# A change to a kernel

A Trainium2 kernel in raw Bass. Each change is traced through the code before it is run; then its result is given, and at the end why.

## The inputs

The reference program's inputs, by name, type and shape:

~~~text
x: float32 [8, 64, 128, 128]
L0_conv_ds_w3: float32 [4, 64, 64, 3, 3]
L0_conv_ds_b3: float32 [4, 64]
L0_conv_ds_w1: float32 [4, 64, 64]
L0_conv_ds_b1: float32 [4, 64]
L0_conv_kg_w1: float32 [8, 16]
L0_conv_kg_b1: float32 [8]
L0_conv_kg_w2: float32 [144, 8]
L0_conv_kg_b2: float32 [144]
L0_conv_lk_filter: float32 [16, 16, 13, 13]
L0_conv_fus_w: float32 [64, 64]
L0_conv_fus_b: float32 [64]
L0_conv_fin_w: float32 [64, 64]
L0_conv_fin_b: float32 [64]
L1_conv_w3: float32 [64, 64, 3, 3]
L1_conv_b3: float32 [64]
L1_conv_w5: float32 [64, 64, 5, 5]
L1_conv_b5: float32 [64]
L1_conv_wr: float32 [64, 10, 1, 1]
L1_conv_br: float32 [64]
~~~

## The kernel

This version passes the check below. Parts that the changes do not touch are left out, as marked.

~~~python
from contextlib import ExitStack
import numpy as np
import concourse.bass as bass
from concourse import mybir
F32 = mybir.dt.float32
F32R = mybir.dt.float32r
ALU = mybir.AluOpType
ACT = mybir.ActivationFunctionType
AX = mybir.AxisListType
P = 128
B, C, H, W = 8, 64, 128, 128
ATT = 16
NI = C - ATT
LK = 13
LEVELS = 4
EPS = 1e-5
NPAIR = H // 2
NPB, NCB = 7, 4
DYN = [(pb, cb) for pb in (2, 3, 4) for cb in (1, 2)]
ND = len(DYN)
NSTAT = NPB * NCB - ND
# ... lines 22 to 28 left out
class Steps:
# ... lines 30 to 33 left out
    def done(self, ins):
        ins.then_inc(self.sem, 1)
# ... lines 36 to 39 left out
    def at(self, eng, image, n):
        eng.wait_ge(self.sem, self.per * image + n)
def conv_kernel(nc, x, w3t, w1t, w1, b3, b1, kgw1t, kgb1, kgw2, kgb2, lkt, fus, fusb, fint, finb,
# ... lines 43 to 49 left out
    with ExitStack() as ctx:
# ... lines 51 to 63 left out
        ps_all = psum("ps_all", [P, 8, 512])
        ps_main, ps_q = ps_all[:, 0:2, :], ps_all[:, 2:4, :]
        ps_stat, ps_chain, ps_edge = (ps_all[:, k, :] for k in range(4, 7))
# ... lines 67 to 80 left out
        b1a = mb("b1a", [P, LEVELS])
# ... lines 82 to 109 left out
        def alone(eng):
            eng.sem_inc(passed, 1)
        def product(pe, o, wh, wl, xh, xl, first, last):
            pe.matmul(o, wh, xh, start=first, stop=False, skip_group_check=True)
            pe.matmul(o, wh, xl, start=False, stop=False, skip_group_check=True)
            return pe.matmul(o, wl, xh, start=False, stop=last, skip_group_check=True)
        def large_filter(pe, o, fh, fl, p0, np_, nq, between):
            tiles = [(pb, cb) for pb in range(NPB) for cb in range(NCB) if (pb, cb) not in DYN] + DYN
            for k, (pb, cb) in enumerate(tiles):
                if k in between:
                    between[k]()
                v = (slice(None), slice(p0 + pb, p0 + pb + np_), slice(cb, cb + nq))
                mm = product(pe, o, lk_h[:, pb, cb, :], lk_l[:, pb, cb, :], fh[v], fl[v],
                             k == 0, k == len(tiles) - 1)
            return mm
# ... lines 125 to 143 left out
        DSTEPS = 6
# ... lines 145 to 159 left out
        def group_mean_pe(pe, steps, image, s_avg):
            steps.at(pe, image, 1)
            pe.matmul(ps_gs[:, 0:1], gav[:, :], small[:, 0:1], start=True, stop=True,
                      skip_group_check=True).then_inc(s_avg, 1)
        def group_var_pe(pe, steps, image, s_avg):
            steps.at(pe, image, 4)
            pe.matmul(ps_gs[:, 1:2], gav[:, :], small[:, 3:4], start=True, stop=True,
                      skip_group_check=True).then_inc(s_avg, 1)
        def group_stats_act(act, steps, image, s_root):
            steps.at(act, image, 5)
            act.activation(small[:, 5:6], small[:, 4:5], ACT.Sqrt).then_inc(s_root, 1)
        def chain_pooled(pe, image, parts, s_sum, s_chain):
            if s_sum is not None:
                s_sum.at(pe, image, s_sum.per)
            k = 0
            for lv, n in parts:
                mm = pe.matmul(ps_chain[0:ATT, k:k + n], w1a[:, lv, :], rsum[:, k:k + n], start=(k == 0),
                               stop=True, skip_group_check=True)
                k += n
            mm.then_inc(s_chain, 1)
        def chain_hidden(pe, image, n, nparts, s_pooled, s_chain):
            pe.wait_ge(s_pooled, nparts * (image + 1))
            alone(pe)
            pe.matmul(ps_chain[0:ATT // 2, 8:8 + n], kg1[:, :], pooled[:, 0:n], start=True, stop=True,
                      skip_group_check=True).then_inc(s_chain, 1)
        def chain_taps(pe, image, n, s_hdn, s_chain):
            pe.wait_ge(s_hdn, image + 1)
            for t in range(9):
                mm = pe.matmul(ps_chain[:, 16 + n * t:16 + n * t + n], kg2[:, t, :], hdn[:, 0:n],
                               start=(t == 0), stop=True, skip_group_check=True)
            mm.then_inc(s_chain, 1)
        def chain_pooled_dve(dve, image, parts, s_pooled, s_chain):
            dve.wait_ge(s_chain, 3 * image + 1)
            k = 0
            for lv, n in parts:
                side = SIDE.get(lv, H)
                dve.tensor_scalar(pooled[:, k:k + n], ps_chain[0:ATT, k:k + n], 1.0 / (side * side),
                                  b1a[0:ATT, lv:lv + 1], ALU.mult, ALU.add).then_inc(s_pooled, 1)
                k += n
        def chain_taps_dve(dve, image, n, s_chain, s_ker):
            dve.wait_ge(s_chain, 3 * image + 3)
            dve.tensor_tensor(kerr[:, 0:n, :], ps_chain[:, 16:16 + 9 * n].rearrange("p (t k) -> p k t", k=n),
                              kb2[:, :].unsqueeze(1).to_broadcast([P, n, 9]), ALU.add).then_inc(s_ker, 1)
        def chain_act(act, image, n, s_chain, s_hdn):
            act.wait_ge(s_chain, 3 * image + 2)
            act.activation(hdn[:, 0:n], ps_chain[0:ATT // 2, 8:8 + n], ACT.Gelu, bias=kb1[:, 0:1]).then_inc(s_hdn, 1)
# ... lines 206 to 227 left out
        with ExitStack() as st:
# ... lines 229 to 231 left out
            NB1, NQ1 = N1 // 2, S1 // 4
# ... lines 233 to 240 left out
            fh = sb("fh1", [P, N1 + 6, NQ1 + 4], F32R, stack=st)
            fl = sb("fl1", [P, N1 + 6, NQ1 + 4], F32R, stack=st)
            z1 = sb("z1", [P, N1, S1], stack=st)
            lh = sb("lh1", [P, 512], F32R, stack=st)
            ll = sb("ll1", [P, 512], F32R, stack=st)
# ... lines 246 to 280 left out
            for r in range(2):
                hp = slice(r * C, r * C + C)
# ... lines 283 to 288 left out
            for q in range(8):
                sp16 = slice(q * ATT, q * ATT + ATT)
                loads += [(fus_r[:, q, :], fus[:, 0:ATT])]
                late += [(kg2[:, :, sp16], kgw2)]
                late_act += [(b1a[sp16, :], b1t[0:ATT, :]), (kb2[sp16, :], kgb2)]
# ... lines 294 to 316 left out
            a_p = s1("a_p")
            a_b = s1("a_b")
            a_g = s1("a_g")
            g_h = s1("g_h")
            NA_G = 3 + 8
            NA_N, NA_P = 7, 13
            NX = 8
# ... lines 324 to 329 stand in the diff
            bn_done = s1("bn_done")
            pl_done = s1("pl_done")
            p_acc = s1("p_acc")
            p2_done = s1("p2_done")
            halo = s1("halo")
            stats = Steps(s1("stats"), GSTEPS + 4)
            avg, root = s1("avg"), s1("root")
# ... lines 337 to 341 left out
            qful, qfree = s1("qful"), s1("qfree")
            r_h = s1("r_h")
            r_l = s1("r_l")
            f_h = s1("f_h")
            sums = Steps(s1("sums"), 1)
            pooled_s, chain, hdn_s, ker_s = s1("pooled"), s1("chain"), s1("hdn"), s1("ker")
            dyn = Steps(s1("dyn"), DSTEPS)
            lk_f = s1("lk_f")
            l_h = s1("l_h")
            l_l = s1("l_l")
            zst = s1("zst")
            ps_lk = ps_edge
# ... lines 354 to 357 left out
            with nc.Block() as block:
                @block.sync
                def _(sp):
                    sp.sem_inc(bn_done, 4)
                    sp.sem_inc(pl_done, 2)
                    for h in range(2):
                        sp.sem_inc(xc_full[h], 64)
# ... lines 365 to 371 stand in the diff
                            sp.wait_ge(bn_done, 2 * (NX * i + 2 * t + h + 1))
                            sp.wait_ge(pl_done, NX * i + 2 * t + h + 1)
                            for r in range(2):
                                sp.dma_start(xc[r * C:r * C + C, h, :, :],
                                             x[i, :, bass.ds(t * 16 + (8 * h + r * (H // 2)), 8), :]
                                             ).then_inc(xc_full[h], 16)
# ... lines 378 to 388 left out
                    def prep_second():
                        load_pair(1, 0)
                        sp.wait_ge(s_zero, 2)
                        with nc.allow_non_contiguous_dma(reason="small weight layouts"):
# ... lines 393 to 397 left out
                            for r in range(2):
                                hp = slice(r * C, r * C + C)
                                sp.dma_start(wrs[hp, :], wr).then_inc(l1_e, 16)
                                for k, v in enumerate((c3b, c5b, br)):
# ... lines 402 to 415 left out
                    def store(i):
                        sp.wait_ge(qfree, 2 + Q * (i + 1))
# ... lines 418 to 431 left out
                def _(pool):
# ... lines 433 to 446 left out
                    def norm(i):
                        for k, (r0, r1) in enumerate(pieces):
# ... lines 449 to 451 left out
                    def body(i, last, first=False):
                        pool.wait_ge(n_l, NCH * (i + 1))
                        alone(pool)
                        for k in range(NCH):
                            pool.wait_ge(r_h, NCH * i + k + 1)
                            r = slice(8 * k, 8 * k + 8)
# ... lines 458 to 489 left out
                    for t in (fh, fl):
# ... lines 491 to 497 left out
                def _(act):
                    def norm(i, k):
                        r0, r1 = pieces[k]
                        act.wait_ge(n_f, NCH * i + k + 1)
                        act.activation(nview(nh, r0, r1), pl1[:, r0:r1, :], ACT.Identity).then_inc(n_h, 1)
                    def filter_high(dr, dc):
                        q = slot(dr, dc) * ATT
                        act.activation(lk_h[:, :, :, q:q + ATT], lk_part(dr, dc), ACT.Identity).then_inc(s_hi, 1)
                    def output_high(m):
                        o = slice(m * P + C, m * P + P)
                        act.activation(ga_h[:, o], gar[:, :], ACT.Identity, scale=slm[:, m:m + 1]).then_inc(g_h, 1)
                    def filter_base(dr, dc):
                        q = slot(dr, dc) * ATT
                        act.activation(lk_base[:, :, q:q + ATT].rearrange("p (b c) m -> p b c m", c=2),
                                       lk_part(dr, dc)[:, 2:5, 1:3, :], ACT.Identity).then_inc(s_base, 1)
                    def body(i, last, first=False):
# ... lines 514 to 519 left out
                        for k in range(NCH):
                            act.wait_ge(main, NCH * i + k + 1)
                            act.wait_ge(r_l, NCH * i + k + 1)
                            act.activation(rf[:, k % 2, :], ps_main[:, k % 2, :], ACT.Relu,
                                           bias=b3p[:, 1:2], accum_out=rs[:, k:k + 1]).then_inc(mfree, 1)
# ... lines 525 to 527 left out
                        if first:
                            act.wait_ge(s_lks, 16 * 8)
                            for dr, dc in PIX:
                                filter_high(dr, dc)
                            for dr, dc in PIX:
                                filter_base(dr, dc)
                            act.wait_ge(a_p, NA_P)
# ... lines 535 to 556 stand in the diff
                        else:
                            steps.at(act, 0, NSTEP)
                            for blk in range(3):
                                for m in range(2):
                                    act.activation(tile5[:, blk, :, par(m)], c5[:, 2 * blk - m + 1, :, :],
                                                   ACT.Identity).then_inc(t5_d, 1)
                                    act.activation(col_w[:, :, blk, par(m)], cls[:, :, 2 * blk - m + 1, :],
                                                   ACT.Identity).then_inc(t5_d, 1)
                    def load_w3(k):
                        for r in range(2):
                            hp = slice(r * C, r * C + C)
# ... lines 568 to 587 left out
                def _(dve):
# ... lines 589 to 593 left out
                    def prep_rest(i):
# ... lines 595 to 604 left out
                        for hf, r0 in ((0, 0), (1, D1 + N1)):
                            hp = slice(hf * C, hf * C + C)
# ... lines 607 to 615 left out
                    def plain(i, k):
                        u = k if k < 3 else QL
                        dve.wait_ge(qful, Q * i + u + 1)
                        dve.tensor_copy(z1[:, 8 * k:8 * k + 8, :].rearrange("p a b -> p (a b)"),
                                        ps_q[:, u % 2, :]).then_inc(qfree, 1)
# ... lines 621 to 626 left out
                    def fused(r):
                        hp = slice(r * C, r * C + C)
                        dve.tensor_copy(idt[hp, :, r * C:r * C + C],
                                        ps_q[hp, 0, 0:LEVELS * C].rearrange("p (l o) -> p l o", o=C)).then_inc(s_cp, 1)
                    def identity_weights():
# ... lines 632 to 635 left out
                        dve.tensor_tensor(bz[:, :], ps_q[:, 1, 0:1], finb_s, ALU.add).then_inc(s_cp, 1)
# ... lines 637 to 651 left out
                    def output_weights(m):
                        o = slice(m * P + C, m * P + P)
# ... lines 654 to 656 left out
                    def step(ins):
                        steps.done(ins)
# ... lines 659 to 695 left out
                    def body(i, last, first=False):
# ... lines 697 to 719 left out
                        if first:
                            dve.wait_ge(a_s, 6)
                            dve.wait_ge(a_p, NA_P)
                            dve.wait_ge(s_late, NLATE)
                        sums.start(i)
                        sums.done(dve.tensor_reduce(rsum[:, 0:1], rs[:, :], AX.X, ALU.add))
# ... lines 726 to 749 stand in the diff
                            dve.wait_ge(s_lo, 8)
                            dve.wait_ge(s_base, 8)
                        dyn.start(i)
                        dynamic_tiles(dve, dyn, kerr[:, 0, :], lk_mid(lk_h), lk_mid(lk_l))
                        if not last:
                            dve.wait_ge(n_l, NCH * (i + 1))
                            alone(dve)
                            prep_rest(i + 1)
                        if first:
                            for m in range(8):
                                output_weights(m)
                        if last:
                            conv5_shift(2, 0)
# ... lines 763 to 770 stand in the diff
                            norm(i + 1, 1)
                        for p in range(4):
                            dve.wait_ge(qful, Q * i + QY + p + 1)
                            if p == 0:
                                dve.wait_ge(qfree, 2 + Q * i + QY)
                            dr, dc = PIX[2 * p]
                            v = z1[:, dr::2, :].rearrange("p n (q s) -> p n q s", s=4)[:, :, :, dc:dc + 2]
                            dve.tensor_tensor(v, v, ps_q[:, p % 2, :].rearrange("p (s n q) -> p n q s", s=2, q=NQ1),
                                              ALU.add).then_inc(qfree, 1)
# ... lines 780 to 809 left out
                def _(pe):
                    def plain(i, k):
                        u = k if k < 3 else QL
                        pe.wait_ge(r_l, 2 + NCH * i + k + 1)
                        pe.wait_ge(qfree, Q * i + u + 1)
                        v = (slice(None), slice(8 * k, 8 * k + 8), slice(2, 2 + S1))
                        product(pe, ps_q[:, u % 2, :].rearrange("p (r c) -> p r c", c=S1), idt_h[:, 0, :],
                                idt_l[:, 0, :], rh[v], rl[v], True, True).then_inc(qful, 1)
                    def body(i, last, first=False):
                        for k in range(NCH):
                            pe.wait_ge(n_l, NCH * i + k + 1)
                            pe.wait_ge(mfree, NCH * i + k + 1)
                            for t in range(9):
# ... lines 823 to 825 left out
                                mm = product(pe, ps_main[:, k % 2, :].rearrange("p (r c) -> p r c", c=S1),
                                             w3h[:, 0, t, :], w3l[:, 0, t, :], vh, vl, t == 0, t == 8)
                            mm.then_inc(main, 1)
                        if first:
                            pe.wait_ge(s_cp, 9)
                        for k in range(3):
                            plain(i, k)
                        pe.wait_ge(r_l, 2 + NCH * (i + 1))
                        if first:
                            pe.wait_ge(s_late, NLATE)
# ... lines 836 to 866 stand in the diff
                            pe.wait_ge(qfree, Q * i + QY + p + 1)
                            for e in range(2):
# ... lines 869 to 874 stand in the diff
                            mm.then_inc(qful, 1)
                    pe.wait_ge(s_ld, NLD)
                    pe.matmul(ps_main[0:NI, 0, 0:P], fus_s[:, ATT:C], fin_s, start=True, stop=True)
                    pe.matmul(ps_main[:, 0, P:P + C], fus_r, fin_s[:, 0, :], start=True,
                              stop=True, skip_group_check=True).then_inc(s_mm, 1)
                    pe.wait_ge(s_cp, 2)
                    for lv in range(LEVELS):
                        pe.matmul(ps_q[:, 0, lv * C:lv * C + C], w1i[:, lv, :, :], gti[:, 0, :],
                                  start=(lv == 0), stop=True, skip_group_check=True)
                    for lv in range(LEVELS):
                        pe.matmul(ps_q[:, 1, 0:1], gti, b1i[:, lv:lv + 1], start=(lv == 0), stop=False)
                    for lv in range(LEVELS):
                        mm = pe.matmul(ps_q[:, 1, 0:1], fin_s, fusb_s, start=False, stop=(lv == LEVELS - 1))
                    mm.then_inc(s_mm, 1)
# ... lines 889 to 896 left out
        G = 2
        NG = B // G
        with ExitStack() as st:
# ... lines 900 to 904 left out
            NQ = {lv: SIDE[lv] // 4 for lv in order}
# ... lines 906 to 911 left out
            TOP = {2: 0, 3: half[2] + 3}
# ... lines 913 to 915 left out
            fh = {lv: fjh[:, :, TOP[lv]:TOP[lv] + half[lv] + 6, 0:NQ[lv] + 4] for lv in order}
            fl = {lv: fjl[:, :, TOP[lv]:TOP[lv] + half[lv] + 6, 0:NQ[lv] + 4] for lv in order}
            z = {lv: sb(f"z{lv}", [P, 2, G, half[lv], SIDE[lv]], stack=st) for lv in order}
            KB = {lv: NB[lv] * NQ[lv] for lv in order}
            AT = {2: 0, 3: KB[2]}
            KJ = KB[2] + KB[3]
            lh = sb("lhj", [P, 2, G, KJ], F32R, stack=st)
            ll = sb("llj", [P, 2, G, KJ], F32R, stack=st)
# ... lines 924 to 931 left out
            convs = [(3, None, ps_stat[:, 0:G * half[3] * SIDE[3]])] + [(2, j, ps_main[:, j, :]) for j in range(G)]
            relus = [(0, slice(j * 128, j * 128 + 128)) for j in range(G)] + [(1 - j, slice(0, 512)) for j in range(G)]
            rf_used = (0, 0, 0, G)
            QI, QY = 4, 4 + NI1
            Q = QY + 8
            ps_j = ps_edge[:, 0:G * NJ * NQ[2]].rearrange("p (g n q) -> p g n q", g=G, q=NQ[2])
            ps_lk = {lv: ps_j[:, :, TOP[lv]:TOP[lv] + half[lv], 0:NQ[lv]] for lv in order}
# ... lines 939 to 954 left out
            qful, qfree = s1("qful"), s1("qfree")
            f_h, f_z = s1("f_h"), s1("f_z")
            pooled_s, chain, hdn_s, ker_s = s1("pooled"), s1("chain"), s1("hdn"), s1("ker")
            dyn = Steps(s1("dyn"), NI1 * DSTEPS)
# ... lines 959 to 961 left out
            l_h = s1("l_h")
            l_l = s1("l_l")
# ... lines 964 to 971 left out
            with nc.Block() as block:
                @block.sync
                def _(sp):
                    sp.sem_inc(mfree, 2 * G)
                    sp.sem_inc(r_l, 2 * G)
                    sp.sem_inc(qfree, 2)
                    sp.sem_inc(l_l, 2)
                    sp.sem_inc(zst, 16)
                    sp.sem_inc(z_up, 1)
                    def halos(g):
                        for k, lv in enumerate(order):
# ... lines 983 to 1011 left out
                def _(pool):
# ... lines 1013 to 1016 left out
                    def norm(g):
                        for k, lv in enumerate(order):
# ... lines 1019 to 1022 left out
                    def body(g, last):
                        for k, (lv, j) in enumerate(items):
# ... lines 1025 to 1033 left out
                        pool.wait_ge(qfree, 2 + Q * g + 4)
                        alone(pool)
                        for lv in order:
                            n, q = half[lv], NQ[lv]
                            for t in (fh[lv], fl[lv]):
# ... lines 1039 to 1059 left out
                def _(act):
                    def norm(g):
                        for k, lv in enumerate(order):
                            act.wait_ge(halo[lv], 32 * G * (g + 1))
                            for j in range(G):
                                ins = act.activation(nview(nh, lv)[:, j], pl[lv][:, j, :, :], ACT.Identity)
                            ins.then_inc(n_h, 1)
                    def relu(g, k):
# ... lines 1068 to 1071 left out
                        src = ps_stat[:, c] if lv == 3 else ps_main[:, j, :]
                        act.activation(rf[:, b, c], src, ACT.Relu, bias=b3p[:, lv:lv + 1],
                                       accum_out=rsum[:, k:k + 1]).then_inc(mfree, 1)
                    def features(g, k):
                        lv = order[k]
                        n, q = NB[lv], NQ[lv]
                        for hf in range(2):
                            act.wait_ge(qful, Q * g + 2 * k + hf + 1)
                            p0 = 3 + n * hf
                            ps = ps_q[:, hf, 0:G * n * (q + 2)].rearrange("p (g n q) -> p g n q", g=G, q=q + 2)
                            act.activation(fh[lv][:, :, p0:p0 + n, 1:q + 2], ps[:, :, :, 0:q + 1], ACT.Identity,
                                           bias=b1a[:, lv:lv + 1]).then_inc(f_h, 1)
                    def filtered(g):
                        act.wait_ge(lk_f, g + 1)
                        for lv in order:
                            for hf in range(2):
                                act.activation(lh[:, hf, :, AT[lv]:AT[lv] + KB[lv]].rearrange(
                                    "p g (n q) -> p g n q", q=NQ[lv]), ps_lk[lv][:, :, NB[lv] * hf:NB[lv] * (hf + 1), :],
                                    ACT.Identity).then_inc(l_h, 1)
                    def body(g, prev):
# ... lines 1092 to 1101 left out
                        chain_act(act, g, NI1, chain, hdn_s)
# ... lines 1103 to 1111 left out
                def _(dve):
                    def edge_bias():
                        e_s.start(0)
                        def step(ins):
                            e_s.done(ins)
# ... lines 1117 to 1134 left out
                    def norm(g):
# ... lines 1136 to 1140 left out
                        for k, lv in enumerate(order):
# ... lines 1142 to 1153 left out
                    def features(g, k):
                        lv = order[k]
                        n, q = NB[lv], NQ[lv]
                        for hf in range(2):
                            dve.wait_ge(f_h, 4 * g + 2 * k + hf + 1)
                            p0 = 3 + n * hf
                            ps = ps_q[:, hf, 0:G * n * (q + 2)].rearrange("p (g n q) -> p g n q", g=G, q=q + 2)
                            v = fh[lv][:, :, p0:p0 + n, 1:q + 2].bitcast(F32)
                            for j in range(G):
                                ins = dve.scalar_tensor_tensor(fl[lv][:, j, p0:p0 + n, 1:q + 2],
                                                               ps[:, j, :, 0:q + 1], b1a[:, lv:lv + 1],
                                                               v[:, j], ALU.add, ALU.subtract)
                            ins.then_inc(qfree, 1)
                    def plain(g, k):
                        lv, j = items[k]
                        dve.wait_ge(qful, Q * g + QI + k + 1)
                        dve.tensor_copy(z[lv][:, g % 2, j, :, :].rearrange("p a b -> p (a b)"),
                                        ps_q[:, k % 2, 0:half[lv] * SIDE[lv]]).then_inc(qfree, 1)
                    def filtered(g):
                        dve.wait_ge(l_h, 4 * g + 4)
                        for lv in order:
                            for j in range(G):
                                o, v = (a[:, :, j, AT[lv]:AT[lv] + KB[lv]].rearrange("p h (n q) -> p h n q", q=NQ[lv])
                                        for a in (ll, lh))
                                dve.tensor_tensor(o, ps_lk[lv][:, j].rearrange("p (h n) q -> p h n q", h=2),
                                                  v.bitcast(F32), ALU.subtract).then_inc(l_l, 1)
                    def add_attention(g, p):
                        dr, dc = PIX[p]
                        dve.wait_ge(qful, Q * g + QY + p + 1)
                        if p == 0:
                            dve.wait_ge(qfree, 2 + Q * g + QY)
                        src = ps_q[:, p % 2, 0:G * KJ].rearrange("p (g k) -> p g k", g=G)
                        for lv in order:
                            v = z[lv][:, g % 2, :, dr::2, dc::4]
                            ins = dve.tensor_tensor(v, v, src[:, :, AT[lv]:AT[lv] + KB[lv]].rearrange(
                                "p g (n q) -> p g n q", q=NQ[lv]), ALU.add)
                        ins.then_inc(qfree, 1)
                    def upsample(g):
                        dve.wait_ge(qfree, 2 + Q * (g + 1))
# ... lines 1193 to 1197 left out
                    def body(g, prev):
# ... lines 1199 to 1222 left out
                        dve.wait_ge(ker_s, g + 1)
                        dyn.start(g)
                        for k in made:
# ... lines 1226 to 1228 left out
                            dyn.wait(dve)
# ... lines 1230 to 1249 left out
                def _(pe):
                    still = [(pb, cb) for pb in range(NPB) for cb in range(NCB) if (pb, cb) not in DYN]
                    def fixed_taps(g):
                        pe.wait_ge(l_l, 2 + 4 * g)
# ... lines 1254 to 1256 left out
                    def dynamic_taps(g, at, ms):
# ... lines 1258 to 1262 left out
                        for m in ms:
# ... lines 1264 to 1269 left out
                            mm = product(pe, ps_lk[lv][:, j], wh, wl, fh[lv][v], fl[lv][v], False, m == ND - 1)
                        if ms[-1] == ND - 1:
                            if at == 0:
                                mm.then_inc(dt_f, 1)
                            if at == NI1 - 1:
                                mm.then_inc(lk_f, 1)
                    def conv(g, k, t):
# ... lines 1277 to 1287 left out
                        mm = product(pe, o, w3h[:, lv - 1, t, :], w3l[:, lv - 1, t, :], vh, vl, t == 0, t == 8)
                        if t == 8:
                            mm.then_inc(main, 1)
                    def attention(g, p):
                        dr, dc = PIX[p]
                        if p == 0:
                            pe.wait_ge(l_l, 2 + 4 * (g + 1))
                        pe.wait_ge(qfree, Q * g + QY + p + 1)
                        for hf in range(2):
                            w = slice(slot(dr, dc) * P + C * (1 - hf), slot(dr, dc) * P + C * (1 - hf) + P)
                            mm = product(pe, ps_q[:, p % 2, 0:G * KJ], ga_h[:, w], ga_l[:, w],
                                         lh[:, hf, :, :].rearrange("p g k -> p (g k)"),
                                         ll[:, hf, :, :].rearrange("p g k -> p (g k)"), hf == 0, hf == 1)
                        mm.then_inc(qful, 1)
                    def pointwise(g, k):
# ... lines 1303 to 1305 left out
                        pe.wait_ge(qfree, Q * g + 2 * k + 2)
                        n, q = NB[lv], NQ[lv] + 2
                        for m, (dr, dc) in enumerate(PIX):
                            a = 112 - ATT * slot(dr, dc)
                            for hf in range(2):
# ... lines 1311 to 1313 left out
                                mm = product(pe, ps_q[:, hf, 0:G * n * q].rearrange("p (g n q) -> p g n q", g=G, q=q),
                                             fa_h[w], fa_l[w], rh[lv][v], rl[lv][v], m == 0, m == 7)
                                if m == 7:
                                    mm.then_inc(qful, 1)
                            if k == 0 and m == 3:
                                chain_hidden(pe, g, NI1, 2, pooled_s, chain)
                    def plain(g, k):
                        lv, j = items[k]
                        pe.wait_ge(qfree, Q * g + QI + k + 1)
# ... lines 1323 to 1362 left out
        with ExitStack() as st:
# ... lines 1364 to 1408 left out
            with nc.Block() as block:
                @block.sync
                def _(sp):
                    for sm, n in ((m_c, 1), (y_d, 2), (f_w, 1), (x_o, 2), (r_l, 1), (q_x, 4), (main, 6), (e_d, 8),
                                  (f_st, 16), (x_z, 4), (q_f, 2)):
                        sp.sem_inc(sm, n)
                    for sm in x_st:
                        sp.sem_inc(sm, 16)
# ... lines 1417 to 1507 left out
                def _(act):
                    def pad_row(i, t):
# ... lines 1510 to 1512 left out
                        act.activation(xw[hp, t % NS, row, :], zrow[hp, :], ACT.Identity,
                                       bias=gn0[hp, bass.ds(i, 1), 0]).then_inc(pad, 1)
                    def high(i, t):
# ... lines 1516 to 1518 left out
                        act.activation(vh[:, t % 2, 8:12, 1:1 + W], cr[:, :, :], ACT.Identity).then_inc(v_h, 1)
# ... lines 1520 to 1523 left out
                    def middle(i, t):
# ... lines 1525 to 1527 left out
                        act.activation(cc[:, :], ps_n1, ACT.Identity).then_inc(m_c, 1)
                    def relu(i, t):
# ... lines 1530 to 1536 left out
                        act.activation(rh[:, t % 2, :, 2:2 + W], yt[:, :, :], ACT.Relu,
                                       bias=b3p[:, 0:1]).then_inc(r_h, 1)
                    def phases(t, s):
                        return t[:, s, :, :, 1:33].rearrange("p d n q -> p n q d")
                    def high_phases(i, t):
                        n = NT * i + t
                        act.wait_ge(q_f, 2 + n - 1)
                        act.activation(phases(rp_h, t % 2), yt[:, :, :].rearrange("p n (q d) -> p n q d", d=4), ACT.Relu,
                                       bias=b3p[:, 0:1]).then_inc(r_h, 1)
                    def low_phases(i, t):
# ... lines 1547 to 1549 left out
                        act.activation(rp_l[:, t % 2, :, :, 1:33].rearrange("p d n q -> p n q d"), v,
                                       ACT.Identity).then_inc(r_p, 1)
                    def features(i, t):
# ... lines 1553 to 1558 left out
                        for hp, u, q0 in ((slice(0, P), 0, 1), (slice(0, C), 1, 1), (slice(C, P), 1, 0),
                                          (slice(0, P), 2, 0), (slice(0, P), 3, 0)):
                            a = 4 * q0 + u - 1
                            ins = act.activation(ft[hp, u, r, q0:q0 + 8], v[hp, :, a:a + 29:4], ACT.Identity,
                                                 bias=b1a[hp, 0:1])
                        ins.then_inc(f_w, 1)
# ... lines 1565 to 1589 left out
                def _(dve):
# ... lines 1591 to 1655 left out
                    for blk in range(2):
                        for m in range(2):
                            ins = dve.tensor_copy(t3f[:, 2 * blk, :, par(m)], s3[:, 2 * blk - m + 1, :, :])
# ... lines 1659 to 1677 left out
                def _(pe):
                    def conv3(i, t):
                        n, s = NT * i + t, t % 2
                        for k, (o, rows) in enumerate(((ps_n1, slice(8, 12)), (ps_all[:, 1 + s, :], slice(0, 8, 2)),
# ... lines 1682 to 1689 left out
                            for kx in range(3):
                                v = (slice(None), s, rows, slice(kx, kx + W))
                                mm = product(pe, o.rearrange("p (a b) -> p a b", b=W), t3_h[:, g, kx, :],
                                             t3_l[:, g, kx, :], vh[v], vl[v], kx == 0, kx == 2)
                            mm.then_inc(main, 1)
                    def pointwise(i, t):
# ... lines 1696 to 1704 left out
                        for dc in range(4):
# ... lines 1706 to 1711 left out
                            mm = product(pe, ps_fa[:, 0:272].rearrange("p (n q) -> p n q", q=34), fa_h[:, dc, :],
                                         fa_l[:, dc, :], rp_h[v], low, dc == 0, dc == 3)
                        mm.then_inc(q_f, 1)
# ... lines 1715 to 1727 left out
        with ExitStack() as st:
# ... lines 1729 to 1745 left out
            lh = sb("lh0", [P, 2, 512], F32R, stack=st)
            ll = sb("ll0", [P, 2, 512], F32R, stack=st)
# ... lines 1748 to 1772 left out
            dyn, d_h, d_l = Steps(sl("dyn"), 11), sl("d_h"), sl("d_l")
            l_h, l_l, qful, qfree, bn = sl("l_h"), sl("l_l"), sl("qful"), sl("qfree"), sl("bn")
# ... lines 1775 to 1790 left out
            with nc.Block() as block:
                @block.sync
                def _(sp):
                    for sm, n in ((m_c, 1), (e_v, 1), (qful, 8), (qfree, NQB), (e_st, 16)):
                        sp.sem_inc(sm, n)
# ... lines 1796 to 1855 left out
                def _(act):
                    def high(n, k, first):
# ... lines 1858 to 1871 left out
                        act.activation(ch[:, k, :, :], src, ACT.Identity).then_inc(v_h, 1)
                    def copy(i, t):
                        act.wait_ge(main, 9 * i + 3 * t + 1)
                        act.wait_ge(e_v, 1 + 3 * i + t)
                        act.activation(cc[:, :], ps_all[:, 0, :], ACT.Identity).then_inc(m_c, 1)
                    def high_dynamic(n, t, first):
# ... lines 1878 to 1880 left out
                        if t == 0:
                            act.activation(w5_h[:, 1:4, 2:5, :], dynf[:, :, :, :], ACT.Identity).then_inc(d_h, 1)
# ... lines 1883 to 1938 left out
                def _(dve):
# ... lines 1940 to 2068 left out
                    def border(s):
# ... lines 2070 to 2080 left out
                        for r in range(2):
                            hp = par(r)
                            ins = dve.tensor_scalar(rowf[hp, 2:2 + W], rowr[hp, :], ms[hp, 0:1], ms[hp, 1:2],
# ... lines 2084 to 2193 left out
                def _(pe):
# ... lines 2195 to 2199 left out
                    def component(i, k):
# ... lines 2201 to 2205 left out
                        for m, pb in enumerate((0, 1, 5, 6, 2, 3, 4)):
# ... lines 2207 to 2210 left out
                            mm = product(pe, ps_all[:, k % 3, :], wh, wl, xh, xl, m == 0, m == NPB - 1)
# ... lines 2212 to 2653 left out
~~~

## The check

Each version is built for the chip and then run in the instruction-level simulator with its race detector on. The run must end, and the outputs must be finite and agree with the reference within bounds. A version can fail by a data race, a semaphore race, a deadlock, NaN or inf, wrong values, a read of memory that it has not written, or a refusal by the build. The simulator fills memory that was never written with NaN and refuses most reads of bytes that still belong to an earlier tile. The race detector takes semaphore waits and drains, with what follows from them, as order. Queue order serves between TensorE's matmuls and transposes, except in the row-tile case below; on another engine it does not order a compute instruction's write after an earlier compute instruction's read, whatever the distance. It also counts as data races, when nothing orders them, two engines on one PSUM bank and 32-partition quadrant, reads included; two matmuls from different row tiles of one tiling mode into one bank and quadrant; and two Pool instructions in which different Q7 cores both read or both write the same 16 partitions, the cores being counted from each operand's start partition. A wait on an engine's compute instruction covers its earlier compute instructions. Most reads of SBUF or PSUM bytes last written under another tensor's name are refused, padding included.

## Change 1, to the kernel above

~~~diff
--- before.py
+++ after.py
@@ -324,6 +324,7 @@
             NCH = S1 // 16
             QF, QL, QY = 3, 5, 6
             Q = QY + 4
+            feat = (ps_q[:, 1, :], ps_stat)
             inner = ((slice(0, C), 2), (slice(C, P), 1))
             pieces = [(0, 8 + 2 * D1)] + [(8 * k + 2 * D1, 8 * k + 8 + 2 * D1) for k in range(1, NCH)]
             xc_full = [s1("xc_full0"), s1("xc_full1")]
@@ -365,7 +366,7 @@
                     sp.sem_inc(mfree, 2)
                     sp.sem_inc(qfree, 2)
                     sp.sem_inc(r_l, 2)
-                    sp.sem_inc(l_l, 1)
+                    sp.sem_inc(l_l, 2)
                     sp.sem_inc(zst, 16)
                     def load_pair(i, t):
                         for h in range(2):
@@ -535,22 +536,23 @@
                             act.wait_ge(s_late, NLATE)
                             act.wait_ge(a_b, 4)
                             act.wait_ge(s_cp, 2)
+                        chain_act(act, i, 1, chain, hdn_s)
                         for hf in range(2):
                             act.wait_ge(qful, Q * i + QF + hf + 1)
                             p0 = 3 + NB1 * hf
-                            ps = ps_q[:, 1 - hf, 0:NB1 * (NQ1 + 2)].rearrange("p (n q) -> p n q", q=NQ1 + 2)
+                            ps = feat[hf][:, 0:NB1 * (NQ1 + 2)].rearrange("p (n q) -> p n q", q=NQ1 + 2)
                             for hp, c0 in inner:
-                                ins = act.activation(fh[hp, p0:p0 + NB1, c0:c0 + NQ1], ps[hp, :, c0 - 1:c0 - 1 + NQ1],
-                                                     ACT.Identity, bias=b1a[hp, 1:2])
-                            ins.then_inc(f_h, 1)
-                        chain_act(act, i, 1, chain, hdn_s)
+                                act.activation(fh[hp, p0:p0 + NB1, c0:c0 + NQ1], ps[hp, :, c0 - 1:c0 - 1 + NQ1],
+                                               ACT.Identity, bias=b1a[hp, 1:2]).then_inc(f_h, 1)
                         if not last:
                             group_stats_act(act, stats, i + 1, root)
                         if first:
                             for m in range(8):
                                 output_high(m)
                         act.wait_ge(lk_f, i + 1)
-                        act.activation(lh[:, :], ps_lk[:, :], ACT.Identity).then_inc(l_h, 1)
+                        for hf in range(2):
+                            m = slice(256 * hf, 256 * hf + 256)
+                            act.activation(lh[:, m], ps_lk[:, m], ACT.Identity).then_inc(l_h, 1)
                         if not last:
                             for k in range(NCH):
                                 norm(i + 1, k)
@@ -726,24 +728,24 @@
                         dve.wait_ge(zst, 16 + 32 * i)
                         for k in range(3):
                             plain(i, k)
+                        chain_pooled_dve(dve, i, ((1, 1),), pooled_s, chain)
                         for hf in range(2):
-                            dve.wait_ge(f_h, 2 * i + hf + 1)
                             p0 = 3 + NB1 * hf
-                            ps = ps_q[:, 1 - hf, 0:NB1 * (NQ1 + 2)].rearrange("p (n q) -> p n q", q=NQ1 + 2)
-                            for hp, c0 in inner:
+                            ps = feat[hf][:, 0:NB1 * (NQ1 + 2)].rearrange("p (n q) -> p n q", q=NQ1 + 2)
+                            for k, (hp, c0) in enumerate(inner):
+                                dve.wait_ge(f_h, 4 * i + 2 * hf + k + 1)
                                 ins = dve.scalar_tensor_tensor(fl[hp, p0:p0 + NB1, c0:c0 + NQ1],
                                                                ps[hp, :, c0 - 1:c0 - 1 + NQ1], b1a[hp, 1:2],
                                                                fh[hp, p0:p0 + NB1, c0:c0 + NQ1].bitcast(F32),
                                                                ALU.add, ALU.subtract)
                             ins.then_inc(qfree, 1)
-                        chain_pooled_dve(dve, i, ((1, 1),), pooled_s, chain)
+                        chain_taps_dve(dve, i, 1, chain, ker_s)
                         if not last:
                             for c in range(NX - 3, NX):
                                 prep_chunk(i + 1, c)
                         if last:
                             conv5_shift(1, 1)
                             conv5_shift(1, 2)
-                        chain_taps_dve(dve, i, 1, chain, ker_s)
                         dve.wait_ge(ker_s, i + 1)
                         if first:
                             dve.wait_ge(s_hi, 8)
@@ -763,8 +765,10 @@
                             conv5_shift(2, 1)
                             conv5_shift(2, 2)
                             assert steps.n == NSTEP, steps.n
-                        dve.wait_ge(l_h, i + 1)
-                        dve.tensor_tensor(ll[:, :], ps_lk[:, :], lh[:, :].bitcast(F32), ALU.subtract).then_inc(l_l, 1)
+                        for hf in range(2):
+                            m = slice(256 * hf, 256 * hf + 256)
+                            dve.wait_ge(l_h, 2 * i + hf + 1)
+                            dve.tensor_tensor(ll[:, m], ps_lk[:, m], lh[:, m].bitcast(F32), ALU.subtract).then_inc(l_l, 1)
                         plain(i, 3)
                         if not last:
                             norm(i + 1, 0)
@@ -836,31 +840,31 @@
                             pe.wait_ge(a_b, 7)
                             pe.wait_ge(a_p, NA_P)
                         chain_pooled(pe, i, ((1, 1),), sums, chain)
-                        pe.wait_ge(qfree, Q * i + QF + 2)
+                        pe.wait_ge(qfree, 2 + Q * i + 2)
                         for j, (dr, dc) in enumerate(PIX):
                             a = 112 - ATT * slot(dr, dc)
                             for hf in range(2):
                                 v = (slice(hf * C, hf * C + C), slice(dr, None, 2), slice(dc, dc + 4 * NQ1 + 5, 4))
                                 w = (v[0], 0, slice(a, a + P))
-                                mm = product(pe, ps_q[:, 1 - hf, 0:NB1 * (NQ1 + 2)].rearrange("p (n q) -> p n q", q=NQ1 + 2),
+                                mm = product(pe, feat[hf][:, 0:NB1 * (NQ1 + 2)].rearrange("p (n q) -> p n q", q=NQ1 + 2),
                                              fa_h[w], fa_l[w], rh[v], rl[v], j == 0, j == 7)
                                 if j == 7:
                                     mm.then_inc(qful, 1)
+                            if j == 2:
+                                chain_hidden(pe, i, 1, 1, pooled_s, chain)
+                        chain_taps(pe, i, 1, hdn_s, chain)
                         pe.wait_ge(qfree, 2 + Q * i + QL)
-                        pe.wait_ge(l_l, i + 1)
+                        pe.wait_ge(l_l, 2 * (i + 1))
                         if first:
                             pe.wait_ge(s_hi, 8)
                             pe.wait_ge(s_lo, 8)
-                        between = {4: lambda: chain_hidden(pe, i, 1, 1, pooled_s, chain),
-                                   10: lambda: chain_taps(pe, i, 1, hdn_s, chain),
-                                   NSTAT: lambda: dyn.at(pe, i, DSTEPS)}
+                        between = {NSTAT: lambda: dyn.at(pe, i, DSTEPS)}
                         if not last:
                             between[NSTAT + 1] = lambda: group_mean_pe(pe, stats, i + 1, avg)
                             between[NSTAT + 4] = lambda: group_var_pe(pe, stats, i + 1, avg)
                         large_filter(pe, ps_lk[:, :].rearrange("p (n q) -> p n q", q=NQ1), fh, fl, 0, N1, NQ1,
                                      between).then_inc(lk_f, 1)
                         plain(i, 3)
-                        pe.wait_ge(l_l, i + 2)
                         if first:
                             pe.wait_ge(a_g, NA_G)
                         for p in range(4):
@@ -869,6 +873,8 @@
                                 dr, dc = PIX[2 * p + e]
                                 o = ps_q[:, p % 2, e * NB1 * NQ1:(e + 1) * NB1 * NQ1]
                                 for hf in range(2):
+                                    if p == 0 and e == 0:
+                                        pe.wait_ge(l_l, 2 * (i + 1) + hf + 1)
                                     g = slice(slot(dr, dc) * P + C * (1 - hf), slot(dr, dc) * P + C * (1 - hf) + P)
                                     m = slice(hf * NB1 * NQ1, (hf + 1) * NB1 * NQ1)
                                     mm = product(pe, o, ga_h[:, g], ga_l[:, g], lh[:, m], ll[:, m], hf == 0, hf == 1)
~~~

### Trace

1. The hunks, in order.
- H1: `feat = (ps_q[:, 1, :], ps_stat)`, that is banks 3 and 4. `ps_main` is banks 0-1, `ps_q` 2-3, `ps_chain` 5, `ps_lk = ps_edge` 6.
- H2: the initial count of `l_l` goes from 1 to 2.
- H3 (act): `chain_act` moves ahead of the feature loop. Features are read from `feat[hf]`. `f_h` is raised 4 times per image, once per partition half. The `lh` copy out of `ps_lk` is split into two 256-column halves, `l_h` twice per image.
- H4 (dve): `chain_pooled_dve` moves before the feature loop, `chain_taps_dve` right after it. The `f_h` waits become `4 * i + 2 * hf + k + 1`.
- H5 (dve): the `ll` subtraction is split into two column halves, waiting on `l_h` at `2 * i + hf + 1`, `l_l` twice per image.
- H6 (pe): the `qfree` wait drops from `Q * i + 5` to `Q * i + 4`. Features for hf=1 go to bank 4. `chain_hidden` runs after j=2 and `chain_taps` after the loop. The `l_l` wait becomes `2 * (i + 1)`, and `pe.wait_ge(l_l, i + 2)` is removed.
- H7 (pe): per-half `l_l` waits before the first attention products.

2. Counts on `qful` and `qfree`, with Q = 10. Per image there are 3 plain, 2 features, 1 plain and 4 attention increments, unchanged by the diff. `qfree` starts at 2. For i=0, `pe.wait_ge(qfree, 2 + Q * i + 2)` is 4, met after dve's `plain(0,0)` and `plain(0,1)`. `plain(i,1)` has u=1 and reads bank 3, so bank 3 is free for hf=0. hf=1 no longer writes bank 2, so `plain(i,2)` may still read bank 2 with no conflict. For i=7 the wait is 74 = 2 + 70 + 2, with the same meaning. The next write of bank 3, pe `plain(i,3)` with u=5, follows `pe.wait_ge(qfree, 2 + Q * i + QL)` = 7, which needs both feature increments.

3. Bank 4 as the new feature target. Are the previous image's feature reads finished? The wait in step 2 covers all ten `qfree` increments of image i-1, and dve's last hf=1 read waited on `f_h` for act's reads. `ps_gs`, written by `group_mean_pe` and `group_var_pe`, is defined in lines left out, so whether it shares bank 4 cannot be read here. The hf=0 and hf=1 products read operands from partitions 0-63 and 64-127, which are different row tiles, and they write banks 3 and 4, so they stay in different banks.

4. The moved chain: is there a cycle? For i=0, pe `chain_pooled` waits on `sums` and raises `chain` to 1. dve runs plain 0..2, whose `qful` counts pe raised earlier, then `chain_pooled_dve` waits for `chain >= 1` and raises `pooled`. pe at j=2 waits for `pooled >= 1` and raises `chain` to 2. act `chain_act` waits for 2 and raises `hdn`, needing nothing later. pe finishes j=7 (`qful` 4 and 5), then `chain_taps` waits for `hdn >= 1` and raises `chain` to 3. dve does the features and then `chain_taps_dve` waits for 3. Each wait is met by an instruction issued earlier in this sequence, so the printed lines form no cycle. Bank 5 accesses alternate pe, dve, pe, act, pe, dve, each behind a wait. `start=True` in `chain_hidden` clears bits in bank 5 only, so the open groups in banks 3 and 4 are untouched.

5. `b1a` for the moved `chain_pooled_dve`. It reads `b1a[0:ATT, 1:2]`, which is loaded through `late_act`. dve has passed `dve.wait_ge(s_late, NLATE)` before it on the first image. Which semaphore `late_act` raises is in lines left out.

6. Finer `f_h` waits: do act and dve meet in one bank and quadrant? For i=0, hf=0, act reads bank 3 partitions 0-63 (`f_h`=1), then partitions 64-127 (`f_h`=2). dve k=0 waits for 1 and reads partitions 0-63 while act may read 64-127. Those are quadrants 0-1 against 2-3, which the Trainium skill, "PSUM — Partial Sum Buffer", reports as running clean within one bank. dve k=1 waits for 2. For hf=1 the waits are 3 and 4 on bank 4, and for i=7 they are 29..32 against 4 increments per image. The `fh` halves are each read after their own increment. This split is along partitions, so it holds.

7. The `l_l` counts. For i=0, `pe.wait_ge(l_l, 2 * (i + 1))` = 2 is met by the initial value. dve raises it to 3 and 4, and pe waits for 3 (hf=0) and 4 (hf=1). For i=1 `large_filter` waits for 4, which covers both dve reads of bank 6 for image 0, and through `l_h` both act reads. For i=7 the waits are 16, 17 and 18, matching 2 + 2·8. The full-bank output `[n, q]` with N1·NQ1 = 512 and NB1 = N1/2 gives NB1·NQ1 = 256, so pe's `m` matches the dve halves. All increments of `l_h` come from act and all later increments of `l_l` from dve, so each wait has one meaning.

8. The split of `ps_lk`: do act and dve meet in bank 6? act, after `act.wait_ge(lk_f, i + 1)`, issues two reads with no wait between them: `ps_lk[:, 0:256]` raising `l_h` to 1, then `ps_lk[:, 256:512]` raising it to 2. dve hf=0 waits on `dve.wait_ge(l_h, 2 * i + hf + 1)` = 1, then reads `ps_lk[:, 0:256]`. That wait covers act's first read only. Act's second read waits on nothing dve does, and dve's first read does not wait for `l_h >= 2`. Both cover all 128 partitions of bank 6, so they share all four quadrants and differ only in columns. The same PSUM page states that a ScalarE read and a VectorE read on one bank and quadrant collide even at disjoint columns, and the check counts such a pair as a data race, reads included. Earlier dve waits do not close it: `ker_s`, `s_lo`, `s_base`, `n_l` and the waits in `dynamic_tiles` precede `lk_f`, because `large_filter` waits on `dyn.at(pe, i, DSTEPS)`. `prep_rest` and `output_weights` have bodies left out, but act's next printed increments after the second copy are `norm(i + 1, k)` on `n_h`, and no printed dve wait on them stands before the subtraction. The pair is unordered from image 0 onward.

9. Weighing. The counts on `qfree`, `f_h`, `l_l` and `chain` agree, and no cycle shows. The use of bank 4 against `ps_gs` cannot be decided from the printed lines. If it were a fault, it would most likely be a conflict on that bank as well. The fault shown by the printed lines is step 8: act's read of `ps_lk[:, 256:512]` and dve's read of `ps_lk[:, 0:256]` are unordered on every schedule. The forecast is a PSUM bank conflict reported as a data race in the first image.

Verdict before the run: it fails with a data race (chance of passing: 4 in 100).

### Result

The version failed with a data race.

~~~text
PsumBankConflict: PSUM bank conflict (core 0): DVE READ(ps_all) and the earlier Activation READ(ps_all) both use PSUM bank 6, partitions 0-31, and nothing orders them: the earlier instruction is Activation instruction #86 and engine DVE is only synchronized with Activation instructions through #85.
Prior Instruction I-789 : ACT Activation out=[dt.float32r@lh1_set+256:[[512, 128], [1, 256]]] in=[dt.float32@ps_all_set+3328:[[4096, 128], [1, 256]], 0, 1, 0] func=ActivationFunctionType.Identity  update:S[p1_l_h]++1
Current Instruction I-1122 : DVE TensorTensor wait:S[p1_l_h]>=1 out=[dt.float32r@ll1_set:[[512, 128], [1, 256]]] in=[dt.float32@ps_all_set+3072:[[4096, 128], [1, 256]], dt.float32@lh1_set:[[512, 128], [1, 256]]] op=AluOpType.subtract  update:S[p1_l_l]++1
~~~

## Trying a fix

Step 8 found it: Activation #86, I-789, reads ps_all+3328 (`ps_lk[:, 256:512]`), while DVE I-1122 reads ps_all+3072 after `l_h>=1`, which covers only #85. DVE's first read must also follow #86; raising its wait keeps every split.

~~~diff
--- before.py
+++ after.py
@@ -768,5 +768,5 @@
                         for hf in range(2):
                             m = slice(256 * hf, 256 * hf + 256)
-                            dve.wait_ge(l_h, 2 * i + hf + 1)
+                            dve.wait_ge(l_h, 2 * i + 2)
                             dve.tensor_tensor(ll[:, m], ps_lk[:, m], lh[:, m].bitcast(F32), ALU.subtract).then_inc(l_l, 1)
                         plain(i, 3)
~~~

Both Activation reads of bank 6 raise `l_h`, so waiting for 2 * i + 2 orders them before either DVE subtraction. The counts end at 16 for i=7, and Activation needs nothing from DVE between its two copies, so no cycle arises. The `l_l` counts and the per-half PE waits stay. The feature reads differ in quadrant. What remains is a fault hidden behind the first, most likely on bank 4 through the left-out `ps_gs`, or in a later image. Chance of passing: 88 in 100.

The patched version passed the check.

The run confirms that a wait for both `l_h` increments orders the pair, and no second fault appeared on bank 4 or in a later image; the patched version was not run on a chip. The patch cures the fault and adds no more order than the bank rule asks. It gives up the overlap of ScalarE's second copy with VectorE's first subtraction. The second pass's wait is now already met; the per-half waits on `l_l` remain. What the forecast said of `ps_gs` rested on left-out lines.

## Why change 1 failed

The deciding rule is stated in the check and in the Trainium skill, "PSUM — Partial Sum Buffer": two engines must not use one bank and quadrant together, reads included, even at disjoint columns. Before the change, one ScalarE read and one wait for its increment covered the whole bank. That page measures an error status and wrong data for colliding readers, so on a chip the result would be expected to suffer whenever the two reads overlap (not run).

The trace in hindsight. Step 8 decided it, naming the same pair and the same wait value as the message. One reason in step 8 does not hold for `n_l`: `dve.wait_ge(n_l, NCH * (i + 1))` stands after `dynamic_tiles`, so `dyn.at(pe, i, DSTEPS)` does not place it before `lk_f`. It still cannot order the pair, because TensorE waits for the same count of `n_l` before `large_filter`.

Steps 3 and 5 rested on left-out lines: where `ps_gs` lies relative to bank 4, and which semaphore `late_act` raises. The closing part of step 8 rested in part on the unseen bodies of `prep_rest` and `output_weights`, as it said; the message confirms that nothing there orders the pair.

The patched version keeps `feat`, the moved chain calls, the per-partition `f_h` waits, the lowered `qfree` wait and the `l_l` counts of step 7. The check therefore accepts bank 4, the `b1a` read, the quadrant split of step 6 and those counts. The trace named no second fault, and the run showed none.

To carry over. When an evacuation of one PSUM bank by two engines is split into pieces with a semaphore count per piece, check that every access of the one engine to that bank and quadrant is ordered before or after every access of the other. Here VectorE's first wait had to cover both ScalarE reads, since nothing held the second one back. A split by columns leaves both engines in the same quadrants, while a split along 32-partition quadrants keeps them apart where each piece's wait covers the other engine's access to the same quadrants.
